# A change to a kernel

A Trainium2 kernel in Tile. Each change is traced through the code before it is run; then its result is given, and at the end why.

## The kernel

This version passes the check below.

~~~python
from contextlib import ExitStack
import concourse.bass as bass
import concourse.tile as tile
from concourse import mybir
from concourse._compat import with_exitstack
F32 = mybir.dt.float32
I32 = mybir.dt.int32
AF = mybir.ActivationFunctionType
ALU = mybir.AluOpType
AX = mybir.AxisListType
P = 128
NEG = -9000000000000000.0
@with_exitstack
def gat_kernel(
    ctx: ExitStack,
    tc: tile.TileContext,
    xT,
    xn,
    xkvT,
    qT,
    adj,
    wsT,
    b_self,
    b_row,
    w_bias,
    b_bias,
    wq,
    bq,
    wkT,
    bk,
    woT,
    bout,
    out,
):
    nc = tc.nc
    B, F, N = xT.shape
    NG, L = adj.shape[3], adj.shape[4]
    H, DH = 16, 32
    C = F // P
    HL = P // DH
    NT = N // P
    BM = B * NG
    S = 2 * NG
    W = H * S
    R = P // 2
    SCALE = float(1.0 / DH**0.5)
    PSUM = bass.MemoryType.PSUM
    DRAM = bass.MemoryType.DRAM
    const = ctx.enter_context(tc.tile_pool(name="const", bufs=1))
    dram = ctx.enter_context(tc.tile_pool(name="dram", bufs=1, space=DRAM))
    load = ctx.enter_context(tc.tile_pool(name="load", bufs=2))
    sfp = ctx.enter_context(tc.tile_pool(name="sfp", bufs=3))
    msk = ctx.enter_context(tc.tile_pool(name="msk", bufs=2))
    ps_s = ctx.enter_context(tc.tile_pool(name="ps_s", bufs=2, space=PSUM))
    ps_acc = ctx.enter_context(tc.tile_pool(name="ps_acc", bufs=4, space=PSUM))
    ws_v = const.tile([P, C, F], F32, name="ws_v")
    qw = const.tile([P, C, B], F32, name="qw")
    bo = const.tile([P, C], F32, name="bo")
    wb_sb = const.tile([P, L], F32, name="wb_sb")
    bb_sb = const.tile([P, 1], F32, name="bb_sb")
    kvn = const.tile([P, C, BM], F32, name="kvn")
    g0 = const.tile([P, C, W], F32, name="g0")
    zero = const.tile([32, P], F32, name="zero")
    cq_d = dram.tile([B, H, 2, NG], F32, name="cq_d")
    vw_d = dram.tile([2, BM, F], F32, name="vw_d")
    bd_d = dram.tile([B, 32, HL, 2, C, DH], F32, name="bd_d")
    g_d = dram.tile([C * C, P, B - 2, W // C], F32, name="g_d")
    g1_d = dram.tile([C * C, P, W // C], F32, name="g1_d")
    nz_d = dram.tile([B, N], F32, name="nz_d")
    xs, xns, rss, adjs, nzs, sfs, cqs, gs, vds = {}, {}, {}, {}, {}, {}, {}, {}, {}
    adds, fulls, wts, outs, held, sf_ps, conds, prods = {}, {}, {}, [], [None], {}, {}, {}
    def load_x(b):
        xs[b] = load.tile([P, C, N], F32, tag="x", name=f"x{b}", bufs=4)
        nc.sync.dma_start(xs[b], xT[b].rearrange("(c p) n -> p c n", p=P))
    def load_xn(b, h):
        t = xns[b, h] = load.tile([P, 2, F], F32, tag="xn", name=f"xn{b}_{h}")
        nc.sync.dma_start(t, xn[b].rearrange("(p j) f -> p j f", j=4)[:, 2 * h : 2 * h + 2])
    def load_adj(b, h):
        t = adjs[b, h] = load.tile([P, 2, S * L], I32, tag="adj", name=f"adj{b}_{h}", bufs=3)
        nc.sync.dma_start(
            t, adj[b, h * 2 * P : (h + 1) * 2 * P].rearrange("(t p) d m l -> p t (d m l)", p=P)
        )
    def load_cq(b):
        cqs[b] = load.tile([P, H // 2, S], F32, tag="cq", name=f"cq{b}")
        for a in range(2):
            nc.sync.dma_start(
                cqs[b][bass.ts(a, R)].rearrange("p h m -> p (h m)"),
                cq_d[b : b + 1, bass.ts(a, H // 2)].rearrange("b h d m -> b (h d m)").partition_broadcast(R),
            )
    def load_keys(b):
        gs[b] = gp.tile([P, C, W], F32, tag="g", name=f"g{b}")
        src = g1_d if b == 1 else g_d[:, :, b - 2]
        nc.sync.dma_start(gs[b].rearrange("p c (a w) -> p (c a) w", a=C), src.rearrange("x p w -> p x w"))
    def load_values(b):
        vds[b] = gp.tile([P, HL, 2, C, DH], F32, tag="vd", name=f"vd{b}", bufs=1)
        for q in range(4):
            nc.sync.dma_start(vds[b][bass.ts(q, 32)], bd_d[b])
    bb = bd_d.rearrange("b r e i c g -> b r e i (c g)")
    def clear_blocks(zero):
        for e in range(HL):
            for i in range(2):
                j = (e * S) // 32 + i
                lo, hi = max(e * S, 32 * j) - 32 * j, min(e * S + S, 32 * j + 32) - 32 * j
                for a, z in ((0, lo), (hi, 32)):
                    if a < z:
                        nc.sync.dma_start(
                            bb[:, a:z, e, i].rearrange("b r w -> r b w"),
                            zero[: z - a].unsqueeze(1).to_broadcast([z - a, B, P]),
                        )
    def blocks():
        vv = vw_d.rearrange("d (b m) (e w) -> d b m e w", m=NG, e=HL)
        for e in range(HL):
            for i in range(2):
                j = (e * S) // 32 + i
                for d in range(2):
                    lo = max(e * S + d * NG, 32 * j)
                    hi = min(e * S + (d + 1) * NG, 32 * j + 32)
                    if lo < hi:
                        m, r = lo - e * S - d * NG, lo - 32 * j
                        nc.sync.dma_start(bb[:, r : r + hi - lo, e, i], vv[d, :, m : m + hi - lo, e])
    def row_sum(b, j):
        if j == 0:
            rss[b] = msk.tile([P, 4], F32, tag="rs", name=f"rs{b}")
        t = xns[b, j // 2]
        nc.scalar.activation(t[:, j % 2], t[:, j % 2], AF.Identity, accum_out=rss[b][:, j : j + 1])
    def row_mask(b, queue=nc.sync):
        t = msk.tile([P, 4], F32, tag="nz4", name=f"nz4_{b}")
        nc.vector.tensor_scalar(t, rss[b], 0.0, None, ALU.not_equal)
        queue.dma_start(nz_d[b].rearrange("(p j) -> p j", j=4), t)
    def load_nz(b, queue=nc.sync):
        nzs[b] = load.tile([P, N], F32, tag="nz", name=f"nz{b}")
        queue.dma_start(nzs[b], nz_d[b : b + 1].partition_broadcast(P))
    def row_sums(b):
        t = rss[b] = load.tile([P, 2, F], F32, tag="xn", name=f"rx{b}")[:, 0]
        nc.gpsimd.tensor_add(t, xs[b][:, 0], xs[b][:, 1])
        for k in range(2, C):
            nc.gpsimd.tensor_add(t, t, xs[b][:, k])
    def row_flags(b):
        ps = ps_acc.tile([P, 512], F32, tag="acc", name=f"ps_nz{b}")
        nc.tensor.matmul(ps[:, :N], ones, rss[b], start=True, stop=True)
        nzs[b] = load.tile([P, N], F32, tag="nz", name=f"nz{b}")
        nc.vector.tensor_scalar(nzs[b], ps[:, :N], 0.0, None, ALU.not_equal)
    def self_feat(b, f, h, parts=((0, range(C)), (1, range(C)))):
        lo, hi = max(NG, h * N // 2), (h + 1) * N // 2
        for i, ks in parts:
            if (i, ks[0]) == (0, 0):
                if (f, h) == (0, 0):
                    sfs[b] = sfp.tile([P, C, N], F32, tag="sf", name=f"sf{b}")
                    nc.scalar.copy(sfs[b][:, :, :NG], kvn[:, :, bass.ts(b, NG)])
                held[0] = ps_acc.tile([P, 512], F32, tag="acc", name=f"ps_sf{b}_{f}{h}")
            for k in ks:
                for a in range(2):
                    nc.tensor.matmul(
                        held[0][bass.ts(a, R), i * N // 2 : i * N // 2 + hi - lo],
                        ws_v[:, k, bass.ds((2 * f + i) * P + a * R, R)], xs[b][:, k, lo:hi],
                        start=(k == 0), stop=(k == C - 1),
                    )
            if (i, ks[-1]) == (1, C - 1):
                sf_ps[b, f, h] = held[0]
    def self_copy(b, f, h):
        lo, hi = max(NG, h * N // 2), (h + 1) * N // 2
        ps = sf_ps.pop((b, f, h))
        for i in range(2):
            nc.vector.scalar_tensor_tensor(
                sfs[b][:, 2 * f + i, lo:hi], nzs[b][:, lo:hi], qw[:, 2 * f + i, b : b + 1],
                ps[:, i * N // 2 : i * N // 2 + hi - lo], ALU.mult, ALU.add,
            )
    def mask_mul(b, h):
        a = adjs[b, h]
        p = prods[b, h] = msk.tile([P, 2 * S, L], F32, tag="prod", name=f"prod{b}_{h}", bufs=1)
        nc.scalar.copy(p.rearrange("p m l -> p (m l)"), a.rearrange("p t m -> p (t m)"))
        nc.gpsimd.tensor_mul(p, p, wb_sb.unsqueeze(1).to_broadcast([P, 2 * S, L]))
    def mask_count(b, h):
        a = adjs.pop((b, h))
        cond = conds[b, h] = msk.tile([P, 2 * S], F32, tag="cond", name=f"cond{b}_{h}")
        nc.vector.tensor_reduce(cond, a.rearrange("p t (m l) -> p (t m) l", l=L), AX.X, ALU.add)
        nc.vector.tensor_scalar(cond, cond, 0.0, NEG, ALU.is_le, ALU.mult)
    def mask_add(b, h):
        nm = 2 * S
        lb = msk.tile([P, nm], F32, tag="lb", name=f"lb{b}_{h}")
        nc.vector.tensor_reduce(lb, prods.pop((b, h)), AX.X, ALU.add)
        add = msk.tile([P, nm], F32, tag="add", name=f"add{b}_{h}")
        nc.vector.scalar_tensor_tensor(add, conds.pop((b, h)), bb_sb, lb, ALU.add, ALU.add)
        both = adds[b, h] = msk.tile([P, 2, 2, S], F32, tag="both", name=f"both{b}_{h}")
        for a in range(2):
            for g in range(2):
                nc.scalar.copy(
                    both[bass.ts(a, R), :, g], add[bass.ts(g, R)].rearrange("p (t m) -> p t m", t=2)
                )
    def full_add(b, nt):
        f = fulls[b, nt] = msk.tile([P, H * S], F32, tag="full", name=f"full{b}_{nt}").rearrange(
            "p (g h m) -> p g h m", g=2, m=S
        )
        shape = [P, 2, H // 2, S]
        nc.gpsimd.tensor_add(
            f, cqs[b].unsqueeze(1).to_broadcast(shape),
            adds[b, nt // 2][:, nt % 2].unsqueeze(2).to_broadcast(shape),
        )
    def scores(b, nt, g, ps):
        keys = gs[b].rearrange("p c (a w) -> p c a w", a=2)
        for k in range(C):
            for a in range(2):
                nc.tensor.matmul(
                    ps[bass.ts(a, R), g, : W // 2], sfs[b][:, k, bass.ds(nt * P + g * R, R)], keys[:, k, a],
                    start=(k == 0), stop=(k == C - 1),
                )
    full = [P, 2, H, NG]
    def weigh(b, nt, ps):
        pw = ps[:, :, : W // 2]
        p4 = pw.rearrange("p a (h m) -> p a h m", m=NG)
        nc.vector.tensor_add(pw, pw, fulls.pop((b, nt)).rearrange("p g h m -> p g (h m)"))
        mx = soft.tile([P, 2, H], F32, tag="mx", name=f"mx{b}_{nt}")
        nc.vector.tensor_reduce(mx, p4, AX.X, ALU.max)
        s = soft.tile(full, F32, tag="s", name=f"s{b}_{nt}", bufs=3)
        nc.vector.tensor_sub(s, p4, mx.unsqueeze(3).to_broadcast(full))
        return s
    def expo(s):
        sw = s.rearrange("p a h m -> p (a h m)")
        nc.scalar.activation(sw, sw, AF.Exp)
    def weigh_half(b, nt, ps, s, a):
        pw = ps[:, a, : W // 2]
        p3 = pw.rearrange("p (h m) -> p h m", m=NG)
        f = fulls[b, nt].rearrange("p g h m -> p g (h m)")[:, a]
        nc.vector.tensor_add(pw, pw, f)
        mx = soft.tile([P, H], F32, tag="mxh", name=f"mx{b}_{nt}{a}")
        nc.vector.tensor_reduce(mx, p3, AX.X, ALU.max)
        nc.vector.tensor_sub(s[:, a], p3, mx.unsqueeze(2).to_broadcast([P, H, NG]))
        nc.scalar.activation(s[:, a], s[:, a], AF.Exp)
    def turn_half(b, nt, s, a):
        sm = soft.tile([P, H], F32, tag="smh", name=f"sm{b}_{nt}{a}")
        nc.vector.tensor_reduce(sm, s[:, a], AX.X, ALU.add)
        nc.vector.reciprocal(sm, sm)
        nc.vector.tensor_mul(s[:, a], s[:, a], sm.unsqueeze(2).to_broadcast([P, H, NG]))
        nc.vector.transpose(
            wts[b][:, nt, bass.ts(a, W // 2)], s[:, a].rearrange("p h m -> p (h m)")
        )
    def normal(b, nt, s):
        sm = soft.tile([P, 2, H], F32, tag="sm", name=f"sm{b}_{nt}")
        nc.vector.tensor_reduce(sm, s, AX.X, ALU.add)
        nc.vector.reciprocal(sm, sm)
        nc.gpsimd.tensor_mul(s, s, sm.unsqueeze(3).to_broadcast(full))
    def turn(b, nt, s):
        if nt == 0:
            wts[b] = work.tile([P, NT, W], F32, tag="wt", name=f"wt{b}")
        nc.vector.transpose(wts[b][:, nt], s.rearrange("p a h m -> p (a h m)"))
    def attend(b, n, banks, tiles=slice(0, NT)):
        wt = wts[b][:, tiles].rearrange("p t (g w) -> p (t g) w", g=2)
        for i in range(2):
            for e in range(HL):
                j = n * HL * S // 32 + e * S // 32 + i
                for q in range(4):
                    r = bass.ts(q, 32)
                    nc.tensor.matmul(
                        banks[q][bass.ts(e, DH)].rearrange("p (t n) -> p t n", n=32),
                        vds[b][r, e, i, q // 2 * 2 + n], wt[r, :, bass.ts(j, 32)],
                        start=(i == 0), stop=(i == 1),
                    )
    def nodes(t, q):
        return t.rearrange("p c (t q n) -> p (c t) q n", q=2, n=32)[:, :, q]
    def finish(b, o, ns, banks):
        for q in range(4):
            c = bass.ds(q // 2 * 2 + ns[0], len(ns))
            nc.vector.tensor_add(
                nodes(o[:, c], q % 2), banks[q].rearrange("p (a n) -> p a n", n=32),
                nodes(sfs[b][:, c], q % 2),
            )
        for n in ns:
            for k in (n, n + 2):
                nc.scalar.activation(o[:, k], o[:, k], AF.Relu, bias=bo[:, k : k + 1])
    def residual(b, c, o):
        nc.gpsimd.tensor_add(o[:, c], o[:, c], xs[b][:, c])
        outs.append((b, c, o))
    def store():
        for b, c, o in outs:
            nc.sync.dma_start(out[b, bass.ts(c, P)], o[:, c])
        outs.clear()
    with tc.tile_pool(name="setup", bufs=1) as sp:
        wq_sb = sp.tile([P, 2, C, F], F32, name="wq_sb")
        wo_sb = sp.tile([P, 2, C, F], F32, name="wo_sb")
        khT = sp.tile([P, 2 * C, BM], F32, name="khT")
        kvT = sp.tile([P, C, BM], F32, name="kvT")
        q_sb = sp.tile([P, C, B], F32, name="q_sb")
        bs_sb = sp.tile([P, C], F32, name="bs_sb")
        bk_sb = sp.tile([P, 2, C], F32, name="bk_sb")
        bq_sb = sp.tile([P, 2, C], F32, name="bq_sb")
        bo_sb = sp.tile([P, 2, C], F32, name="bo_sb")
        bqw = sp.tile([P, 2, C], F32, name="bqw")
        bqbd = sp.tile([P, 2, C, DH], F32, name="bqbd")
        ones = sp.tile([P, P], F32, name="ones")
        br_sb = sp.tile([P, F], F32, name="br_sb")
        ws_q = load.tile([P, C, F], F32, tag="x", name="ws_q", bufs=4)
        wk_sb = [sfp.tile([P, C, F], F32, tag="sf", name=f"wk{d}") for d in range(2)]
        with tc.tile_pool(name="setup_k", bufs=1) as sk, tc.manual_schedule():
            xkv = sk.tile([P, C, BM], F32, name="xkv")
            nzk = sk.tile([P, BM], F32, name="nzk")
            rsk = sk.tile([P, BM], F32, name="rsk")
            nc.vector.memset(ones, 1.0)
            nc.vector.memset(bqbd, 0.0)
            nc.gpsimd.memset(zero, 0.0)
            warm = ps_acc.tile([P, 512], F32, tag="acc", name="ps_warm")
            for _ in range(8):
                nc.tensor.matmul(warm[:, :P], ones, ones, start=True, stop=True)
            def rows(sb, src):
                nc.sync.dma_start(sb, src.rearrange("(c p) f -> p c f", p=P))
            def kv_rows(k, n):
                rows(xkv[:, k : k + n], xkvT[k * P : (k + n) * P])
                rows(ws_v[:, k : k + n], wsT[k * P : (k + n) * P])
            kv_rows(0, 1)
            kv_rows(1, 1)
            rows(q_sb, qT)
            rows(ws_q, wsT[F:])
            kv_rows(2, 2)
            nc.sync.dma_start(bs_sb, b_self)
            for d in range(2):
                rows(wk_sb[d], wkT[d])
            nc.sync.dma_start(bk_sb, bk)
            for d in range(2):
                rows(wq_sb[:, d], wq[d])
            nc.sync.dma_start(br_sb, b_row.partition_broadcast(P))
            load_x(0)
            nc.sync.dma_start(wb_sb, w_bias.partition_broadcast(P))
            load_adj(0, 0)
            nc.sync.dma_start(bq_sb, bq)
            nc.sync.dma_start(bb_sb, b_bias.partition_broadcast(P))
            nc.sync.dma_start(bo_sb, bout)
            for d in range(2):
                rows(wo_sb[:, d], woT[d])
            load_x(1)
            load_adj(0, 1)
            nc.gpsimd.tensor_add(rsk, xkv[:, 0], xkv[:, 1])
            for k in range(2, C):
                nc.gpsimd.tensor_add(rsk, rsk, xkv[:, k])
            kv_ps = [ps_acc.tile([P, 512], F32, tag="acc", name=f"ps_kv{fc}") for fc in range(C)]
            def kv_terms(fc, k):
                nc.tensor.matmul(
                    kv_ps[fc][:, :BM], ws_v[:, k, bass.ts(fc, P)], xkv[:, k],
                    start=(k == 0), stop=(k == C - 1),
                )
            for k in range(2):
                for fc in range(C):
                    kv_terms(fc, k)
            ps = ps_s.tile([P, 2, 512], F32, tag="s", name="ps_q")
            for fc in range(C):
                for i in range(C):
                    nc.tensor.matmul(
                        ps[:, fc % 2, fc // 2 * B : (fc // 2 + 1) * B],
                        ws_q[:, i, bass.ts(fc, P)], q_sb[:, i],
                        start=(i == 0), stop=(i == C - 1),
                    )
            nc.vector.tensor_copy(
                qw.rearrange("p (i a) b -> p a i b", a=2),
                ps[:, :, : 2 * B].rearrange("p a (i b) -> p a i b", b=B),
            )
            ps = ps_s.tile([P, 2, 512], F32, tag="s", name="ps_nzk")
            for fc in range(C):
                for k in range(2, C):
                    kv_terms(fc, k)
                if fc == 0:
                    nc.tensor.matmul(ps[:, 0, :BM], ones, rsk, start=True, stop=True)
                    nc.vector.tensor_scalar(nzk, ps[:, 0, :BM], 0.0, None, ALU.not_equal)
            for fc in range(C):
                qp = sk.tile([P, B, NG], F32, tag="qp", name=f"qp{fc}", bufs=3)
                engine = nc.gpsimd if fc % 2 else nc.vector
                engine.tensor_mul(
                    qp, nzk.rearrange("p (b m) -> p b m", m=NG),
                    qw[:, fc].unsqueeze(2).to_broadcast([P, B, NG]),
                )
                nc.vector.tensor_add(
                    kvn[:, fc], kv_ps[fc][:, :BM], qp.rearrange("p b m -> p (b m)")
                )
                nc.scalar.activation(kvT[:, fc], kvn[:, fc], AF.Identity, bias=bs_sb[:, fc : fc + 1])
            row_sums(0)
            def key_rows(d, jc):
                ps = ps_acc.tile([P, 512], F32, tag="acc", name=f"ps_k{d}{jc}")
                for k in range(C):
                    nc.tensor.matmul(
                        ps[:, :BM], wk_sb[d][:, k, bass.ts(jc, P)], kvT[:, k],
                        start=(k == 0), stop=(k == C - 1),
                    )
                nc.scalar.activation(
                    khT[:, d * C + jc], ps[:, :BM], AF.Identity, bias=bk_sb[:, d, jc : jc + 1],
                )
            def bias_terms(d, c):
                t = msk.tile([P, H * S], F32, tag="full", name=f"bqt{d}{c}")[:, :F]
                nc.vector.scalar_tensor_tensor(
                    t, wq_sb[:, d, c], 1.0, br_sb, ALU.mult, ALU.mult, accum_out=bqw[:, d, c : c + 1],
                )
            def biases():
                nc.vector.tensor_add(bqw, bqw, bq_sb)
                for hl in range(HL):
                    nc.vector.tensor_scalar(
                        bqbd[bass.ts(hl, DH), :, :, hl], bqw[bass.ts(hl, DH)], SCALE, None, ALU.mult
                    )
                nc.vector.tensor_add(bo, bo_sb[:, 0], bo_sb[:, 1])
                nc.vector.tensor_add(bo, bo, bs_sb)
            for d in range(2):
                key_rows(d, 0)
        with tc.tile_pool(name="setup_g", bufs=4) as sg, tc.manual_schedule():
            def bias_scores(d):
                ps = ps_acc.tile([P, 512], F32, tag="acc", name=f"ps_c{d}")
                for c in range(C):
                    nc.tensor.matmul(
                        ps[bass.ts(c, DH), :BM], bqbd[:, d, c], khT[:, d * C + c],
                        start=True, stop=True,
                    )
                t = msk.tile([P, H * S], F32, tag="full", name=f"c{d}")[:, :BM]
                nc.scalar.copy(t, ps[:, :BM])
                for c in range(C):
                    nc.gpsimd.dma_start(
                        cq_d[:, bass.ts(c, HL), d].rearrange("b h m -> h b m"),
                        t[c * DH : c * DH + HL].rearrange("p (b m) -> p b m", m=NG),
                    )
            def values(t, ds, k):
                rows = min(P, BM - t * P)
                if k == 0:
                    held[0] = ps_acc.tile([P, 512], F32, tag="acc", name=f"ps_v{t}{ds[0]}")
                ps = held[0]
                for i, d in enumerate(ds):
                    nc.tensor.matmul(
                        ps[bass.ds(i * rows, rows)], kvT[:, k, bass.ds(t * P, rows)], wo_sb[:, d, k],
                        start=(k == 0), stop=(k == C - 1),
                    )
                if k == C - 1:
                    v = msk.tile([P, H * S], F32, tag="full", name=f"v{t}{ds[0]}")[:, :F].rearrange(
                        "p (e c g) -> p e c g", c=C, g=DH
                    )
                    nc.vector.tensor_copy(v, ps.rearrange("p (c e g) -> p e c g", c=C, g=DH))
                    for i, d in enumerate(ds):
                        nc.gpsimd.dma_start(
                            vw_d[d, bass.ds(t * P, rows)],
                            v[bass.ds(i * rows, rows)].rearrange("p e c g -> p (e c g)"),
                        )
            stages = {}
            def keys(fc, d, hg):
                if (fc, hg) not in stages:
                    stages[fc, hg] = sg.tile([P, B, HL, 2, NG], F32, tag="st", name=f"st{fc}{hg}")
                st = stages[fc, hg]
                for half in range(2):
                    ps = ps_s.tile([P, 2, 512], F32, tag="s", name=f"ps_g{fc}{d}{hg}{half}")
                    for i in range(2):
                        r = bass.ts(2 * half + i, DH)
                        nc.tensor.matmul(
                            ps[:, i, :BM], wq_sb[r, d, hg, bass.ts(fc, P)], khT[r, d * C + hg],
                            start=True, stop=True,
                        )
                    to = st[:, :, bass.ds(2 * half, 2), d].rearrange("p b h m -> p h b m")
                    of = ps[:, :, :BM].rearrange("p h (b m) -> p h b m", m=NG)
                    if half == 0:
                        nc.scalar.activation(to, of, AF.Copy, scale=SCALE)
                    else:
                        nc.vector.tensor_scalar(to, of, SCALE, None, ALU.mult)
                if d == 1:
                    nc.sync.dma_start(
                        g0[:, fc, bass.ts(hg, W // C)], st[:, 0].rearrange("p h d m -> p (h d m)")
                    )
                    nc.sync.dma_start(g1_d[C * fc + hg], st[:, 1].rearrange("p h d m -> p (h d m)"))
                    nc.sync.dma_start(g_d[C * fc + hg], st[:, 2:])
            def self_step(b, f, h, i, k):
                self_feat(b, f, h, ((i, (k, k + 1)),))
                if (i, k) == (1, C - 2):
                    self_copy(b, f, h)
            ahead = [(key_rows, (d, hg)) for hg in range(1, C) for d in range(2)]
            ahead += [(row_flags, (0,)), (biases, ())]
            other = [(bias_scores, (0,)), (bias_scores, (1,))]
            other += [(self_step, (0, 0, 0, i, k)) for i in range(2) for k in (0, 2)]
            other += [(values, (t, (d,), k)) for t in range(2) for d in range(2) for k in range(C)]
            other += [(values, (2, (0, 1), k)) for k in range(C)] + [(row_flags, (1,))]
            other += [(self_step, (0, 1, 0, i, k)) for i in range(2) for k in (0, 2)]
            order = [(fc, d, hg) for fc in range(C) for hg in range(C) for d in range(2)]
            done = 0
            for n, k in enumerate(order):
                keys(*k)
                if n < len(ahead):
                    f, args = ahead[n]
                    bias_terms(n // C, n % C)
                    f(*args)
                    continue
                while done * (len(order) - len(ahead)) < (n + 1 - len(ahead)) * len(other):
                    f, args = other[done]
                    f(*args)
                    done += 1
                if n == 8:
                    mask_mul(0, 0)
                    mask_count(0, 0)
                if n == 12:
                    mask_add(0, 0)
                    load_cq(0)
                    row_sums(1)
                if n == 26:
                    full_add(0, 0)
    soft = ctx.enter_context(tc.tile_pool(name="soft", bufs=2))
    gp = ctx.enter_context(tc.tile_pool(name="gp", bufs=2))
    work = ctx.enter_context(tc.tile_pool(name="work", bufs=2))
    gs[0] = g0
    with tc.manual_schedule():
        load_keys(1)
        prev = None
        o = None
        banks = None
        for b in range(B):
            def ahead(nt):
                if nt < 2:
                    return ((b, nt, 1),)
                return ((b + 1, 0, 0), (b + 1, 1, 0)) if nt == 3 and b + 1 < B else ()
            for nt in range(NT):
                store()
                if nt == 0 and b + 2 < B:
                    load_xn(b + 2, 0)
                    load_xn(b + 2, 1)
                if nt == 1:
                    if b + 1 < B:
                        load_adj(b + 1, 0)
                        load_cq(b + 1)
                    if b == 0:
                        clear_blocks(zero)
                        blocks()
                if nt == 2:
                    load_values(b)
                    if 0 < b < B - 1:
                        load_keys(b + 1)
                    if b + 2 < B:
                        load_x(b + 2)
                    if b + 1 < B:
                        load_adj(b + 1, 1)
                if prev is not None:
                    normal(*prev)
                ps = ps_s.tile([P, 2, 512], F32, tag="s", name=f"ps_s{b}_{nt}")
                for part in ahead(nt):
                    self_feat(*part)
                if nt == 2 and b > 0:
                    banks = [ps_acc.tile([P, 512], F32, tag="acc", name=f"ps_o{b - 1}_{q}") for q in range(4)]
                    for n in range(2):
                        attend(b - 1, n, [t[:, bass.ts(n, N // 2)] for t in banks])
                    o = work.tile([P, C, N], F32, tag="o", name=f"o{b - 1}")
                    finish(b - 1, o, (0, 1), banks)
                for g in range(2):
                    scores(b, nt, g, ps)
                if nt == 0:
                    mask_mul(b, 1)
                    mask_count(b, 1)
                if nt == 1:
                    mask_add(b, 1)
                if nt == 2 and b + 1 < B:
                    mask_mul(b + 1, 0)
                    mask_count(b + 1, 0)
                if nt == 3 and b + 1 < B:
                    mask_add(b + 1, 0)
                last = b == B - 1
                for part in ahead(nt):
                    self_copy(*part)
                if nt == 3 and b + 2 < B:
                    row_mask(b + 2)
                if last and nt == NT - 1:
                    s = soft.tile(full, F32, tag="s", name=f"s{b}_{nt}", bufs=3)
                    weigh_half(b, nt, ps, s, 0)
                    turn(*prev)
                    weigh_half(b, nt, ps, s, 1)
                else:
                    s = weigh(b, nt, ps)
                    expo(s)
                    if prev is not None:
                        turn(*prev)
                if nt < NT - 1:
                    full_add(b, nt + 1)
                elif b + 1 < B:
                    full_add(b + 1, 0)
                if nt >= 2 and b > 0:
                    residual(b - 1, 2 * nt - 4, o)
                    residual(b - 1, 2 * nt - 3, o)
                if b + 2 < B:
                    if 0 < nt < 3:
                        row_sum(b + 2, 2 * nt - 2)
                        row_sum(b + 2, 2 * nt - 1)
                    if nt == 3:
                        load_nz(b + 2)
                prev = (b, nt, s)
        store()
        b = B - 1
        turn_half(*prev, 0)
        turn_half(*prev, 1)
        o = work.tile([P, C, N], F32, tag="o", name=f"o{b}")
        out_b = out[b].rearrange("(c p) n -> p c n", p=P)
        most = [ps_acc.tile([P, 512], F32, tag="acc", name=f"ps_o{b}_{q}") for q in range(4)]
        pairs = [ps_s.tile([P, 2, 512], F32, tag="s", name=f"ps_o{b}_{q}_2") for q in range(2)]
        rest = [pairs[q // 2][:, q % 2] for q in range(4)]
        parts = []
        for lo, hi, banks in ((0, NT - 1, most), (NT - 1, NT, rest)):
            width = (hi - lo) * R
            parts.append((slice(2 * lo, 2 * hi), slice(lo * P, hi * P), width, banks))
            for n in range(2):
                attend(b, n, [t[:, bass.ts(n, width)] for t in banks], slice(lo, hi))
        for ts, ns, width, banks in parts:
            for q in range(4):
                c = bass.ds(q // 2 * 2, 2)
                def of(t):
                    return t[:, c].rearrange("p c (t q n) -> p c t q n", q=2, n=32)[:, :, ts, q % 2]
                nc.vector.tensor_add(
                    of(o), banks[q][:, : 2 * width].rearrange("p (c t n) -> p c t n", c=2, n=32), of(sfs[b])
                )
            for c in range(C):
                nc.scalar.activation(o[:, c, ns], o[:, c, ns], AF.Relu, bias=bo[:, c : c + 1])
        ns = parts[0][1]
        for c in range(3):
            nc.gpsimd.tensor_add(o[:, c, ns], o[:, c, ns], xs[b][:, c, ns])
            nc.sync.dma_start(out_b[:, c, ns], o[:, c, ns])
        ns = parts[1][1]
        nc.vector.tensor_add(o[:, :, ns], o[:, :, ns], xs[b][:, :, ns])
        nc.sync.dma_start(out_b[:, :, ns], o[:, :, ns])
        ns = parts[0][1]
        nc.vector.tensor_add(o[:, 3, ns], o[:, 3, ns], xs[b][:, 3, ns])
        nc.sync.dma_start(out_b[:, 3, ns], o[:, 3, ns])
def kernel(**inputs):
    import numpy as np
    import concourse.bacc as bacc
    from concourse.bass_utils import run_bass_kernel_spmd
    given = {k: np.asarray(v) for k, v in inputs.items()}
    x = given["x"]
    mask = given["mask_BxSxSx11_ik0"]
    w = {k[len("L0_cond_"):]: v for k, v in given.items() if k.startswith("L0_cond_")}
    B, N, F = x.shape
    NG = 20
    def chunked(a):
        return np.moveaxis(a.reshape(*a.shape[:-1], F // P, P), -1, 0)
    host = {
        "xT": x.transpose(0, 2, 1),
        "xn": x,
        "xkvT": x[:, :NG].reshape(B * NG, F).T,
        "qT": given["cond_1024"].T,
        "adj": np.stack([mask[:, :, :NG], mask[:, :NG].transpose(0, 2, 1, 3)], axis=2),
        "wsT": w["W_self"].T,
        "b_self": chunked(w["b_self"]),
        "b_row": w["b_self"].reshape(1, -1),
        "w_bias": w["w_bias"].reshape(1, -1),
        "b_bias": w["b_bias"].reshape(1, 1),
        "wq": w["Wq"],
        "bq": chunked(w["bq"]),
        "wkT": w["Wk"].transpose(0, 2, 1),
        "bk": chunked(w["bk"]),
        "woT": w["Wout"].reshape(2, F, F).transpose(0, 2, 1),
        "bout": chunked(w["bout"]),
    }
    nc = bacc.Bacc("TRN2", target_bir_lowering=False, num_devices=1)
    arrays, args = {}, []
    for name, a in host.items():
        a = np.ascontiguousarray(a)
        arrays[f"in_{name}"] = a
        args.append(nc.dram_tensor(f"in_{name}", a.shape, mybir.dt.from_np(a.dtype), kind="ExternalInput").ap())
    args.append(nc.dram_tensor("out_T", (B, F, N), F32, kind="ExternalOutput").ap())
    with tile.TileContext(nc) as tc:
        gat_kernel(tc, *args)
    r = run_bass_kernel_spmd(nc, [arrays], core_ids=[0])
    return np.ascontiguousarray(np.asarray(r.results[0]["out_T"]).transpose(0, 2, 1))
~~~

## The check

Each version is built for the chip and then run in the instruction-level simulator with its race detector on. The run must end, and the outputs must be finite and agree with the reference within bounds. A version can fail by a data race, a semaphore race, a deadlock, NaN or inf, wrong values, a read of memory that it has not written, or a refusal by the build. The simulator fills memory that was never written with NaN and refuses most reads of bytes that still belong to an earlier tile. Tile gives a tile its slot at its first write; tiles of one tag take their slots in the order in which the code first writes them, while other ready work may be reordered; a deadlock over slots is found when the kernel is built. The race detector takes semaphore waits and drains, with what follows from them, as order. Queue order serves between TensorE's matmuls and transposes, except in the row-tile case below; on another engine it does not order a compute instruction's write after an earlier compute instruction's read, whatever the distance. It also counts as data races, when nothing orders them, two engines on one PSUM bank and 32-partition quadrant, reads included; two matmuls from different row tiles of one tiling mode into one bank and quadrant; and two Pool instructions in which different Q7 cores both read or both write the same 16 partitions, the cores being counted from each operand's start partition. A wait on an engine's compute instruction covers its earlier compute instructions. Most reads of SBUF or PSUM bytes last written under another tensor's name are refused, padding included.

## Change 1, to the kernel above

~~~diff
--- before.py
+++ after.py
@@ -307,9 +307,9 @@
                 rows(ws_v[:, k : k + n], wsT[k * P : (k + n) * P])
             kv_rows(0, 1)
             kv_rows(1, 1)
+            kv_rows(2, 2)
             rows(q_sb, qT)
             rows(ws_q, wsT[F:])
-            kv_rows(2, 2)
             nc.sync.dma_start(bs_sb, b_self)
             for d in range(2):
                 rows(wk_sb[d], wkT[d])
@@ -339,6 +339,9 @@
             for k in range(2):
                 for fc in range(C):
                     kv_terms(fc, k)
+            for fc in range(2):
+                for k in range(2, C):
+                    kv_terms(fc, k)
             ps = ps_s.tile([P, 2, 512], F32, tag="s", name="ps_q")
             for fc in range(C):
                 for i in range(C):
@@ -352,12 +355,11 @@
                 ps[:, :, : 2 * B].rearrange("p a (i b) -> p a i b", b=B),
             )
             ps = ps_s.tile([P, 2, 512], F32, tag="s", name="ps_nzk")
-            for fc in range(C):
+            nc.tensor.matmul(ps[:, 0, :BM], ones, rsk, start=True, stop=True)
+            nc.vector.tensor_scalar(nzk, ps[:, 0, :BM], 0.0, None, ALU.not_equal)
+            for fc in range(2, C):
                 for k in range(2, C):
                     kv_terms(fc, k)
-                if fc == 0:
-                    nc.tensor.matmul(ps[:, 0, :BM], ones, rsk, start=True, stop=True)
-                    nc.vector.tensor_scalar(nzk, ps[:, 0, :BM], 0.0, None, ALU.not_equal)
             for fc in range(C):
                 qp = sk.tile([P, B, NG], F32, tag="qp", name=f"qp{fc}", bufs=3)
                 engine = nc.gpsimd if fc % 2 else nc.vector
@@ -393,8 +395,6 @@
                     )
                 nc.vector.tensor_add(bo, bo_sb[:, 0], bo_sb[:, 1])
                 nc.vector.tensor_add(bo, bo, bs_sb)
-            for d in range(2):
-                key_rows(d, 0)
         with tc.tile_pool(name="setup_g", bufs=4) as sg, tc.manual_schedule():
             def bias_scores(d):
                 ps = ps_acc.tile([P, 512], F32, tag="acc", name=f"ps_c{d}")
@@ -431,62 +431,84 @@
                             v[bass.ds(i * rows, rows)].rearrange("p e c g -> p (e c g)"),
                         )
             stages = {}
-            def keys(fc, d, hg):
-                if (fc, hg) not in stages:
-                    stages[fc, hg] = sg.tile([P, B, HL, 2, NG], F32, tag="st", name=f"st{fc}{hg}")
-                st = stages[fc, hg]
-                for half in range(2):
-                    ps = ps_s.tile([P, 2, 512], F32, tag="s", name=f"ps_g{fc}{d}{hg}{half}")
-                    for i in range(2):
-                        r = bass.ts(2 * half + i, DH)
+            HB = B // 2
+            def keys(runs):
+                pairs = [ps_s.tile([P, 2, 512], F32, tag="s", name=f"ps_g{runs[0]}{i}") for i in range(2)]
+                at = 0
+                for fc, hg, d, lo, hi in runs:
+                    n = (hi - lo) * HB * NG
+                    for hl in range(HL):
+                        r = bass.ts(hl, DH)
                         nc.tensor.matmul(
-                            ps[:, i, :BM], wq_sb[r, d, hg, bass.ts(fc, P)], khT[r, d * C + hg],
-                            start=True, stop=True,
+                            pairs[hl // 2][:, hl % 2, at : at + n], wq_sb[r, d, hg, bass.ts(fc, P)],
+                            khT[r, d * C + hg, lo * HB * NG : hi * HB * NG], start=True, stop=True,
                         )
-                    to = st[:, :, bass.ds(2 * half, 2), d].rearrange("p b h m -> p h b m")
-                    of = ps[:, :, :BM].rearrange("p h (b m) -> p h b m", m=NG)
-                    if half == 0:
-                        nc.scalar.activation(to, of, AF.Copy, scale=SCALE)
-                    else:
-                        nc.vector.tensor_scalar(to, of, SCALE, None, ALU.mult)
-                if d == 1:
-                    nc.sync.dma_start(
-                        g0[:, fc, bass.ts(hg, W // C)], st[:, 0].rearrange("p h d m -> p (h d m)")
-                    )
-                    nc.sync.dma_start(g1_d[C * fc + hg], st[:, 1].rearrange("p h d m -> p (h d m)"))
-                    nc.sync.dma_start(g_d[C * fc + hg], st[:, 2:])
+                    at += n
+                at = 0
+                for fc, hg, d, lo, hi in runs:
+                    n = (hi - lo) * HB * NG
+                    if (fc, hg) not in stages:
+                        stages[fc, hg] = sg.tile([P, B, HL, 2, NG], F32, tag="st", name=f"st{fc}{hg}")
+                    st = stages[fc, hg]
+                    for half in range(2):
+                        to = st[:, lo * HB : hi * HB, bass.ts(half, 2), d].rearrange("p b h m -> p h b m")
+                        of = pairs[half][:, :, at : at + n].rearrange("p h (b m) -> p h b m", m=NG)
+                        if half == 0:
+                            nc.scalar.activation(to, of, AF.Copy, scale=SCALE)
+                        else:
+                            nc.vector.tensor_scalar(to, of, SCALE, None, ALU.mult)
+                    at += n
+                    if d == 1 and hi == 2:
+                        nc.sync.dma_start(
+                            g0[:, fc, bass.ts(hg, W // C)], st[:, 0].rearrange("p h d m -> p (h d m)")
+                        )
+                        nc.sync.dma_start(g1_d[C * fc + hg], st[:, 1].rearrange("p h d m -> p (h d m)"))
+                        nc.sync.dma_start(g_d[C * fc + hg], st[:, 2:])
             def self_step(b, f, h, i, k):
                 self_feat(b, f, h, ((i, (k, k + 1)),))
                 if (i, k) == (1, C - 2):
                     self_copy(b, f, h)
-            ahead = [(key_rows, (d, hg)) for hg in range(1, C) for d in range(2)]
-            ahead += [(row_flags, (0,)), (biases, ())]
-            other = [(bias_scores, (0,)), (bias_scores, (1,))]
+            other = [(biases, ()), (row_flags, (0,)), (bias_scores, (0,)), (bias_scores, (1,))]
             other += [(self_step, (0, 0, 0, i, k)) for i in range(2) for k in (0, 2)]
             other += [(values, (t, (d,), k)) for t in range(2) for d in range(2) for k in range(C)]
             other += [(values, (2, (0, 1), k)) for k in range(C)] + [(row_flags, (1,))]
             other += [(self_step, (0, 1, 0, i, k)) for i in range(2) for k in (0, 2)]
-            order = [(fc, d, hg) for fc in range(C) for hg in range(C) for d in range(2)]
+            halves = [(fc, hg, d, i) for fc in range(C) for hg in range(C) for d in range(2) for i in range(2)]
+            bursts = []
+            for n in range(0, len(halves), 3):
+                runs = []
+                for fc, hg, d, i in halves[n : n + 3]:
+                    if runs and runs[-1][:3] == (fc, hg, d):
+                        runs[-1] = (fc, hg, d, runs[-1][3], i + 1)
+                    else:
+                        runs.append((fc, hg, d, i, i + 1))
+                bursts.append(runs)
+            rest = [(d, hg) for hg in range(C) for d in range(2)]
+            first = None
             done = 0
-            for n, k in enumerate(order):
-                keys(*k)
-                if n < len(ahead):
-                    f, args = ahead[n]
-                    bias_terms(n // C, n % C)
-                    f(*args)
+            for n, runs in enumerate(bursts):
+                while rest and any(fc == 0 and (d, hg) == rest[0] for fc, hg, d, _, _ in runs):
+                    key_rows(*rest.pop(0))
+                    if n == 0:
+                        key_rows(*rest.pop(0))
+                keys(runs)
+                if rest:
+                    for d in range(2):
+                        bias_terms(d, n)
                     continue
-                while done * (len(order) - len(ahead)) < (n + 1 - len(ahead)) * len(other):
+                first = n if first is None else first
+                while done * (len(bursts) - first) < (n + 1 - first) * len(other):
                     f, args = other[done]
                     f(*args)
                     done += 1
-                if n == 8:
+                if n == 6:
                     mask_mul(0, 0)
                     mask_count(0, 0)
-                if n == 12:
+                if n == 8:
                     mask_add(0, 0)
                     load_cq(0)
                     row_sums(1)
-                if n == 26:
+                if n == 18:
                     full_add(0, 0)
     soft = ctx.enter_context(tc.tile_pool(name="soft", bufs=2))
     gp = ctx.enter_context(tc.tile_pool(name="gp", bufs=2))
~~~

### Trace

**Step 1. The hunks.**
- Hunk 1: `kv_rows(2, 2)` moves ahead of the `q_sb` and `ws_q` loads on `nc.sync`. It touches `xkv` and `ws_v`.
- Hunk 2: `kv_terms` for fc 0–1, k 2–3 moves before `ps_q`. It touches `kv_ps[0..1]`, tag `acc`.
- Hunk 3: the `ps_nzk` matmul and the `nzk` write leave the loop. The loop covers fc 2–3.
- Hunk 4: `key_rows(d, 0)` leaves `setup_k`. It touches `khT` and tag `acc`.
- Hunk 5a: `keys` takes bursts. It uses two `ps_s` tiles (tag `s`) at a column offset `at`, writes `st`, and has a new DMA condition.
- Hunk 5b: there are new lists `other`, `bursts` and `rest`, new call points for `key_rows` and `bias_terms`, and triggers at n = 6, 8 and 18.

**Step 2. Sizes.** The shapes are not printed. `values` covers t = 0, 1 with 128 rows. At t = 2 it puts two directions into 128 partitions, which implies 64 rows. That gives BM = 320, B = 16 and HB·NG = 160. C = 4, HL = 4 and W // C = 160.

**Step 3. Hunks 1–3.** Does each `kv_ps[fc]` still get k = 0, 1, 2, 3 in order?
- The first loop gives k 0–1 to all fc. Hunk 2 gives k 2–3 to fc 0–1, and hunk 3 gives them to fc 2–3. `start=(k == 0)` fires once per tile.
- The `start=True` matmuls issued in between target `ps_q` and `ps_nzk`, which are other tiles in other banks. No open group loses its written-bits.
- `rsk` and `ones` are written earlier in the code than the moved matmul. `qw` and `nzk` are both written before the `qp` loop.
- `ps_q` and `ps_nzk` fill the two `s` slots, and VectorE reads release them.

**Step 4. Bursts and `khT`.** There are 64 halves, hence 22 bursts, and the last burst holds one half. `rest` holds (d, hg) pairs and starts (0,0), (1,0), (0,1), (1,1), and so on. Is every `khT[:, d*C+hg]` written before `keys` reads it? Runs are written (hg, d, lo:hi) with fc = 0.
- n = 0 runs (0,0,0:2), (0,1,0:1). It pops (0,0), and `if n == 0` pops (1,0). The head (0,1) does not match.
- n = 1 runs (0,1,1:2), (1,0,0:2). It pops (0,1).
- n = 2 runs (1,1,0:2), (2,0,0:1). It pops (1,1), then (0,2).
- n = 3 runs (2,0,1:2), (2,1,0:2). It pops (1,2).
- n = 4 runs (3,0,0:2), (3,1,0:1). It pops (0,3) and (1,3), and `rest` is empty.

All eight `key_rows` calls precede their first reader, so the two calls removed in hunk 4 are recovered at n = 0. Their operands `wk_sb`, `kvT` and `bk_sb` live in `sfp` and `sp`, and both pools are still open.

**Step 5. `bias_terms`.** `if rest:` holds after n = 0, 1, 2 and 3, so `bias_terms(d, n)` covers c = 0..3 for both d. It is never called with c = 4. All eight `bqw` columns exist when `biases` runs as `other[0]` at `first` = 4.

**Step 6. PSUM columns in `keys`.**
- A burst has at most three halves, so `at + n` ≤ 480, within 512. Burst 0 writes 0:320 then 320:480. Burst 1 writes 0:160 then 160:480. Burst 21 writes 0:160.
- Two `start=True` matmuls share a bank. The Trainium skill, PSUM — Partial Sum Buffer, states that the first-matmul flag clears the bank's bits but not its data. Each matmul here is `start=True, stop=True` with nothing accumulating, so the earlier columns survive.
- The second loop recomputes `at` in the same way and reads only written columns.

**Step 7. Row tiles and banks.** Can two row tiles meet in one bank?
- The output is `pairs[hl // 2][:, hl % 2, ...]`, and each `[:, i]` is 512 fp32, one bank. Row tile hl (partitions 32·hl) maps to its own bank in every run of the burst.
- The second run's write into a bank comes from the same row tile. The same skill page states that matmuls start and complete in program order.
- When a slot is reused by the next burst, the first write waits for the old tile's release. The release follows its readers, which waited for the old matmuls. This holds even if the slots swap between pairs.
- `pairs[0]` is read only by ScalarE (`half == 0`) and `pairs[1]` only by VectorE. All matmuls are traced before the reads, and the bank-level dependency within a tile puts a reader behind the later run's write.

No two engines share a bank unordered.

**Step 8. Staging values.**
- `to` is `st[:, lo*HB:hi*HB, ts(half, 2), d]` viewed as p h b m, shape [128, 2, 8 or 16, 20]. `of` has the same shape.
- Head `2*half + i` matches `hl`. The `khT` columns `lo*160:hi*160` match batches `lo*8:hi*8`.
- For stage (0,0), burst 0 writes d = 0 whole and d = 1 batches 0–7 with hi = 1, so no DMA fires. Burst 1 writes batches 8–15 with hi = 2, and the three DMAs follow.
- For stage (0,1), burst 2's merged run has d = 1 and hi = 2, and d = 0 was finished in burst 1.
- Stage (3,3) closes in burst 21.
- The half (d = 1, i = 1) is always a stage's last, so the DMAs fire once, on a full tile.

**Step 9. `other`.** The length is 4+4+16+4+1+4 = 33, spread over 18 bursts by `done*18 < (n-3)*33`.
- `done` reaches 2 at n = 4, 4 at n = 5, 10 at n = 8, 28 at n = 18 (27·18 = 486 < 495), and 33 at n = 21 (32·18 = 576 < 594).
- `bias_scores` at n = 5 follows `biases` and all of `khT`. `load_cq(0)` at n = 8 follows both `bias_scores` calls.
- `row_flags(0)` (index 1) precedes `self_copy` (index 7). `row_sums(1)` at n = 8 precedes `row_flags(1)` (index 28, n = 19).
- The triggers 6, 8 and 18 all lie past the `continue`. `full_add(0, 0)` follows `mask_add` and `load_cq`.
- `held[0]` is used in unbroken groups of four entries, and `keys` does not touch it.

**Step 10. Slots.** Could a slot wait form a cycle?
- Tag `s`: a burst takes both slots, and their previous readers are earlier in the code.
- Tag `st` (4 slots): a burst touches at most two stages, and older stages are freed by DMAs already traced.
- Tag `full` (2 slots): the last `v` tile is index 27, traced at n = 18 before `full_add(0, 0)`. The long-lived `full0_0` blocks no setup tile.
- Tag `acc` (4 slots): `kv_ps` is drained before `key_rows`, and at most one held tile is open afterwards.
- Tag `sf` (3 slots): `wk0`, `wk1` and `sf0` fit.

Every wait points backwards in code order, and no pool grows.

**Step 11. Tile name.** `f"ps_g{runs[0]}{i}"` yields text with brackets, commas and spaces, and it is unique per burst. The Trainium skill does not say which names the builder accepts, so the verdict does not rest on this point.

**Step 12. Forecast.** No fault was found in the accumulation order, the `khT` and `bqw` coverage, the staging indices or the slots. The riskiest new access is the second run's matmul into an already written bank. It is closed by `pairs[hl // 2][:, hl % 2, at : at + n]` with `start=True, stop=True`, which keeps one row tile per bank, disjoint columns and no accumulation. The remaining doubt is the tile name at build time. The version is expected to pass.

Verdict before the run: it passes the check (chance of passing: 88 in 100).

### Result

The version passed the check. It also gave the right result on a Trainium2 chip.

## Why change 1 passed

A near version failed with a data race:

~~~text
PsumBankConflict: PSUM bank conflict (core 0): PE WRITE(ps_g000_243) and the earlier PE WRITE(ps_g000_243) both use PSUM bank 2, partitions 0-31, and nothing orders them: the earlier instruction is PE instruction #50 and engine PE is only synchronized with PE instructions through #49. PSUM collision: two Tensor Engine matmuls from different row tiles (stationary operands at SBUF partitions 0 and 64, tiling mode 32x128) write the same PSUM bank quadrant (partitions 0-127 and 0-127) without ordering. The PE array runs different row tiles of one tiling mode concurrently; on trn2 this is NRT error 1004 (PSUM_COLLISION) at 4 or more fp32 columns per matmul and silently wrong sums at 1-2 columns.
[cut]
~~~

From that version to this one (the hunks that bear on the fault; 9 others are left out):

~~~diff
--- before.py
+++ after.py
@@ -441,72 +431,83 @@
                             v[bass.ds(i * rows, rows)].rearrange("p e c g -> p (e c g)"),
                         )
-            HB = B // 2 * NG
-            def keys(fc, hg):
-                st = sg.tile([P, B, HL, 2, NG], F32, tag="st", name=f"st{fc}{hg}")
-                pairs = [ps_s.tile([P, 2, 512], F32, tag="s", name=f"ps_g{fc}{hg}{i}") for i in range(2)]
-                pairs.append(ps_x.tile([P, 2, 512], F32, tag="x", name=f"ps_g{fc}{hg}2"))
-                def head(d, hl, to, cols):
-                    r = bass.ts(hl, DH)
-                    nc.tensor.matmul(
-                        to, wq_sb[r, d, hg, bass.ts(fc, P)], khT[r, d * C + hg, cols], start=True, stop=True,
-                    )
-                for hl in range(HL):
-                    head(0, hl, pairs[hl // 2][:, hl % 2, :BM], slice(0, BM))
-                for hl in range(2):
-                    head(1, hl, pairs[2][:, hl, :BM], slice(0, BM))
-                for i in range(2):
-                    for hl in range(2):
-                        head(1, 2 + hl, pairs[hl][:, i, BM : BM + HB], bass.ts(i, HB))
-                for d, hl, t in ((0, 0, 0), (0, 2, 1), (1, 0, 2)):
-                    to = st[:, :, hl : hl + 2, d].rearrange("p b h m -> p h b m")
-                    of = pairs[t][:, :, :BM].rearrange("p h (b m) -> p h b m", m=NG)
-                    if hl == 0:
-                        nc.scalar.activation(to, of, AF.Copy, scale=SCALE)
-                    else:
-                        nc.vector.tensor_scalar(to, of, SCALE, None, ALU.mult)
-                for hl in range(2):
-                    nc.vector.tensor_scalar(
-                        st[:, :, 2 + hl, 1].rearrange("p (i b) m -> p i b m", i=2),
-                        pairs[hl][:, :, BM : BM + HB].rearrange("p i (b m) -> p i b m", m=NG),
-                        SCALE, None, ALU.mult,
-                    )
-                nc.sync.dma_start(
-                    g0[:, fc, bass.ts(hg, W // C)], st[:, 0].rearrange("p h d m -> p (h d m)")
-                )
-                nc.sync.dma_start(g1_d[C * fc + hg], st[:, 1].rearrange("p h d m -> p (h d m)"))
-                nc.sync.dma_start(g_d[C * fc + hg], st[:, 2:])
+            stages = {}
+            HB = B // 2
+            def keys(runs):
+                pairs = [ps_s.tile([P, 2, 512], F32, tag="s", name=f"ps_g{runs[0]}{i}") for i in range(2)]
+                at = 0
+                for fc, hg, d, lo, hi in runs:
+                    n = (hi - lo) * HB * NG
+                    for hl in range(HL):
+                        r = bass.ts(hl, DH)
+                        nc.tensor.matmul(
+                            pairs[hl // 2][:, hl % 2, at : at + n], wq_sb[r, d, hg, bass.ts(fc, P)],
+                            khT[r, d * C + hg, lo * HB * NG : hi * HB * NG], start=True, stop=True,
+                        )
+                    at += n
+                at = 0
+                for fc, hg, d, lo, hi in runs:
+                    n = (hi - lo) * HB * NG
+                    if (fc, hg) not in stages:
+                        stages[fc, hg] = sg.tile([P, B, HL, 2, NG], F32, tag="st", name=f"st{fc}{hg}")
+                    st = stages[fc, hg]
+                    for half in range(2):
+                        to = st[:, lo * HB : hi * HB, bass.ts(half, 2), d].rearrange("p b h m -> p h b m")
+                        of = pairs[half][:, :, at : at + n].rearrange("p h (b m) -> p h b m", m=NG)
+                        if half == 0:
+                            nc.scalar.activation(to, of, AF.Copy, scale=SCALE)
+                        else:
+                            nc.vector.tensor_scalar(to, of, SCALE, None, ALU.mult)
+                    at += n
+                    if d == 1 and hi == 2:
+                        nc.sync.dma_start(
+                            g0[:, fc, bass.ts(hg, W // C)], st[:, 0].rearrange("p h d m -> p (h d m)")
+                        )
+                        nc.sync.dma_start(g1_d[C * fc + hg], st[:, 1].rearrange("p h d m -> p (h d m)"))
+                        nc.sync.dma_start(g_d[C * fc + hg], st[:, 2:])
             def self_step(b, f, h, i, k):
                 self_feat(b, f, h, ((i, (k, k + 1)),))
                 if (i, k) == (1, C - 2):
                     self_copy(b, f, h)
-            other = [(bias_scores, (0,)), (bias_scores, (1,))]
+            other = [(biases, ()), (row_flags, (0,)), (bias_scores, (0,)), (bias_scores, (1,))]
             other += [(self_step, (0, 0, 0, i, k)) for i in range(2) for k in (0, 2)]
             other += [(values, (t, (d,), k)) for t in range(2) for d in range(2) for k in range(C)]
             other += [(values, (2, (0, 1), k)) for k in range(C)] + [(row_flags, (1,))]
             other += [(self_step, (0, 1, 0, i, k)) for i in range(2) for k in (0, 2)]
+            halves = [(fc, hg, d, i) for fc in range(C) for hg in range(C) for d in range(2) for i in range(2)]
+            bursts = []
+            for n in range(0, len(halves), 3):
+                runs = []
+                for fc, hg, d, i in halves[n : n + 3]:
+                    if runs and runs[-1][:3] == (fc, hg, d):
+                        runs[-1] = (fc, hg, d, runs[-1][3], i + 1)
+                    else:
+                        runs.append((fc, hg, d, i, i + 1))
+                bursts.append(runs)
+            rest = [(d, hg) for hg in range(C) for d in range(2)]
+            first = None
             done = 0
-            for n in range(C * C):
-                keys(n // C, n % C)
-                if n < C:
+            for n, runs in enumerate(bursts):
+                while rest and any(fc == 0 and (d, hg) == rest[0] for fc, hg, d, _, _ in runs):
+                    key_rows(*rest.pop(0))
+                    if n == 0:
+                        key_rows(*rest.pop(0))
+                keys(runs)
+                if rest:
                     for d in range(2):
                         bias_terms(d, n)
-                        if n + 1 < C:
-                            key_rows(d, n + 1)
-                    if n == C - 1:
-                        biases()
-                        row_flags(0)
                     continue
-                while done * (C * C - C) < (n + 1 - C) * len(other):
+                first = n if first is None else first
+                while done * (len(bursts) - first) < (n + 1 - first) * len(other):
                     f, args = other[done]
                     f(*args)
                     done += 1
-                if n == 4:
+                if n == 6:
                     mask_mul(0, 0)
                     mask_count(0, 0)
-                if n == 6:
+                if n == 8:
                     mask_add(0, 0)
                     load_cq(0)
                     row_sums(1)
-                if n == 13:
+                if n == 18:
                     full_add(0, 0)
     soft = ctx.enter_context(tc.tile_pool(name="soft", bufs=2))
~~~

The weakest place is the new `keys`, which puts a second matmul into a PSUM bank that a first one has just written. Each matmul contracts over 32 partitions, `r = bass.ts(hl, DH)`, so `hl` selects the row tile. The deciding rule is in the message, and the Trainium skill, PSUM — Partial Sum Buffer, agrees: writes from different row tiles of one tiling mode into one bank and quadrant collide, and queue order does not separate them.

The line that holds is `pairs[hl // 2][:, hl % 2, at : at + n]`. The bank depends on `hl` alone, and a second run only moves `at`, so `at + n` is at most 480 of 512 columns. Both writers of a bank are the same row tile, for which queue order serves.

The near version broke that mapping. `head(0, hl, pairs[hl // 2][:, hl % 2, :BM], ...)` writes `pairs[0][:, 0]` from SBUF partition 0. Then `head(1, 2 + hl, pairs[hl][:, i, BM : BM + HB], ...)` with `hl = 0`, `i = 0` writes the same bank from partition 64. The message names tile `ps_g000_243` and stationary operands at partitions 0 and 64, and no other bank of that tile has writers from both, so this is the pair. The columns, 0:320 and 320:480, were disjoint, and that did not help.

The trace in hindsight. Step 7 decided it: each row tile `hl` keeps its own bank in every run, the property the near version lacked. Step 6 closed the written-bits question for the shared bank.

Step 2 inferred BM = 320 and B = 16 from `values`, since the input shapes are not printed; HL = 4 follows from the printed `P // DH`, and C = 4 was stated without a derivation. Step 7's claim that readers follow the later run's write rested on Tile's bank-level dependency tracking; the clean race check bears it out. The doubt in step 11 about the name `f"ps_g{runs[0]}{i}"` is settled: the build accepted it. The slot counts of step 10 also held, as no deadlock was found.

To carry over. When a change packs several 32-row matmuls into spare columns of a PSUM bank, list for each bank the start partition of every writer's stationary operand. Disjoint columns do not help; among matmuls of one tiling mode, each bank and quadrant must keep one row tile unless a wait or an explicit drain separates the writers.
